# A change to a kernel

A Trainium2 kernel in raw Bass. Each change is traced through the code before it is run; then its result is given, and at the end why.

## The inputs

From the reference program:

~~~python
kernel_name = 'mk_adj_resnorm_d4_adj_r2_8dc669'
~~~

The reference program's inputs, by name, type and shape:

~~~text
x: float32 [32, 256, 256]
adj: float32 [32, 256, 256]
nodemask: bool [32, 256]
L0_gnn_W: float32 [256, 512]
L1_gnn_W1: float32 [256, 256]
L1_gnn_b1: float32 [256]
L1_gnn_W2: float32 [256, 256]
L1_gnn_b2: float32 [256]
L1_gnn_W3: float32 [256, 256]
L1_gnn_b3: float32 [256]
L2_gnn_W_qkv: float32 [256, 1536]
L2_gnn_W_out: float32 [512, 256]
L2_gnn_b_out: float32 [256]
L3_gnn_W_qk: float32 [128, 256]
L3_gnn_W_v: float32 [256, 256]
~~~

## The kernel

This version passes the check below. Parts that the changes do not touch are left out, as marked.

~~~python
from contextlib import ExitStack
import numpy as np
import concourse.bass as bass
from concourse import mybir
F32 = mybir.dt.float32
F32R = mybir.dt.float32r
ALU = mybir.AluOpType
ACT = mybir.ActivationFunctionType
AX = mybir.AxisListType
def graph_blocks_kernel(nc, x_d, adj_d, nodemask, xT_d, adjT_d, w0_d, w123_d, L1_b1, L1_b2, L1_b3, wqkv_d, wout_d,
                        L2_bout, w3_d, out):
    G, N, F = out.shape
    P = 128
    NT = N // P
    FT = F // P
    D = 64
# ... lines 17 to 21 left out
    ADJS = 4
    QK_SCALE = D ** -0.5
    BIG = 2.0 ** 100
    L3C = 2 * D + F
    HALF = 16
    assert (N, F, PAIRS, G % 2) == (256, 256, 4, 0)
    out_d = out.rearrange("g (n p) f -> g p n f", p=P)
    ctx = ExitStack()
    with ctx:
        def sb(name, shape, dt=F32):
            return ctx.enter_context(nc.sbuf_tensor(name, shape, dt))
        def sem(name):
            return ctx.enter_context(nc.semaphore(name))
        def sems(name, n=2):
            return [sem(f"{name}_{i}") for i in range(n)]
# ... lines 37 to 44 left out
        one = sb("one", [1, 1])
        minus_half = sb("minus_half", [P, NT])
        eps = sb("eps", [P, NT])
# ... lines 48 to 59 left out
        xT_sb = sb("xT_sb", [P, 2, FT, N])
# ... lines 61 to 68 left out
        adjT = [sb(f"adjT_{s}", [P, ADJS, NT, N], F32R) for s in "hl"]
# ... lines 70 to 73 left out
        x1_pre = sb("x1_pre", [P, NT, F])
        x1 = sb("x1", [P, NT, F])
# ... lines 76 to 78 left out
        x2_pre = sb("x2_pre", [P, NT, F])
        x2 = sb("x2", [P, NT, F])
# ... lines 81 to 92 left out
        x3_pre = sb("x3_pre", [P, NT, F])
        x3 = sb("x3", [P, NT, F])
        x3T = [sb(f"x3T_{s}", [P, FT, N], F32R) for s in "hl"]
        qkv3 = sb("qkv3", [P, NT, L3C])
        w3_raw = qkv3
        k3 = sb("k3", [P, NT, 2, D], F32R)
        gate_junk = sb("gate_junk", [P, NT, 2, D])
# ... lines 100 to 104 left out
        gate_prob = sb("gate_prob", [1, N])
        gate_col = sb("gate_col", [P, NT])
        x4_pre = sb("x4_pre", [P, NT, F])
        y_sb = sb("y_sb", [P, 2, NT, F])
        wout_raw = y_sb.rearrange("p b t f -> p (b t) f")
# ... lines 110 to 113 left out
            return early_sup if g == 1 else sup
        def hid_of(g):
# ... lines 116 to 121 stand in the diff
        minus_mean = sb("minus_mean", [P, 2, NT])
        centre = sb("centre", [P, 2, NT])
# ... lines 124 to 129 left out
        VALUES = 6
        Y = 4
        X3T = 4
        PROJ3 = 0
        ADJK = 4
        GATE_ROW = 5
        GATE_COL = 5
        SUP = (5, 4, 1)
        HID = (1, 5)
        QK = (3, 6, 1, 0)
# ... lines 140 to 143 left out
        def bank(n):
            return psum[:, n]
        def bank2(n):
            return psum[:, n:n + 2]
# ... lines 148 to 150 left out
        (dma_mask, dma_w3, dma_wqkv, dma_wout, dma_biases) = (
            sem(n) for n in ("dma_mask", "dma_w3", "dma_wqkv", "dma_wout", "dma_biases"))
        dma_x, dma_adj, dma_mask_row, dma_out = (sems(n) for n in ("dma_x", "dma_adj", "dma_mask_row", "dma_out"))
        dma_xT, dma_adjT = sems("dma_xT"), sems("dma_adjT")
# ... lines 155 to 161 stand in the diff
                             "pe_gcn", "pe_x2T", "pe_v", "pe_qk", "pe_scores", "pe_probT", "pe_pv",
                             "pe_y", "pe_x3T", "pe_proj3", "pe_adjk", "pe_gate_row", "pe_gate_col"))
        pe_sup, pe_hid = sems("pe_sup", 3), sems("pe_hid")
        (act_w, act_mask, act_mask_fp, act_xT, act_adjT, act_deg, act_exp_adj, act_minus_big, act_sup0, act_self,
         act_x1_hi, act_x2T, act_v, act_qk, act_exp, act_probT, act_oT, act_x3T, act_qkv3, act_gate_exp,
         act_gate_col) = (
            sem(n) for n in ("act_w", "act_mask", "act_mask_fp", "act_xT", "act_adjT", "act_deg", "act_exp_adj",
                             "act_minus_big", "act_sup0", "act_self", "act_x1_hi", "act_x2T", "act_v", "act_qk",
                             "act_exp", "act_probT", "act_oT", "act_x3T", "act_qkv3", "act_gate_exp",
                             "act_gate_col"))
        act_sup, act_hid, act_hid_hi = sems("act_sup", 3), sems("act_hid"), sems("act_hid_hi")
# ... lines 173 to 186 stand in the diff
            return min(PAIRS * g + p + 1, PAIRS * G)
        def nth2(g, p, i):
            return min(2 * (PAIRS * g + p) + i + 1, 2 * PAIRS * G)
        def live(g):
# ... lines 191 to 213 stand in the diff
            def fetch(dst, src, g, semaphore):
                sp.dma_start(dst[:, g % 2], src[bass.ds(g, 1)].rearrange("g p n f -> (g p) n f")) \
                    .then_inc(semaphore[g % 2], 16)
            def load_x(g):
                fetch(xT_sb, xT_d, g, dma_xT)
# ... lines 219 to 222 left out
            def load_nodes(g):
                fetch(x_sb, x_d, g, dma_x)
                sp.dma_start(mask_row[:, g % 2], nodemask[bass.ds(g, 1)].broadcast_to([P, N])) \
# ... lines 226 to 230 left out
            def load(g):
                reuse(sp, dve_x1_pre, once(g - 2))
                reuse(sp, dve_adjT, once(g - 2))
                reuse(sp, dve_xT, once(g - 2))
                reuse(sp, dve_adj_sum, once(g - 2))
                reuse(sp, act_deg, once(g - 2))
                reuse(sp, dve_extra, once(g - 2))
# ... lines 238 to 243 stand in the diff
                sp.dma_start(out_d[bass.ds(g, 1)].rearrange("g p n f -> (g p) n f"), y_sb[:, b]) \
                    .then_inc(dma_out[b], 16)
            sp.dma_start(mask_all_u8[:, :], nodemask).then_inc(dma_mask, 16)
            load_x(0)
            def load_w0(half):
                sp.dma_start(w0_raw[:, :, (1 - half) * F:(2 - half) * F], w0_d[half]).then_inc(dma_w0[half], 16)
            def load_w123(i):
                sp.dma_start(w123_raw[:, i], w123_d[i]).then_inc(dma_w123[i], 16)
# ... lines 252 to 261 left out
            sp.dma_start(b1_col[:, :], L1_b1.rearrange("(k p) -> p k", p=P), allow_slow_non_contiguous=True) \
                .then_inc(dma_biases, 16)
            sp.dma_start(b2_col[:, :], L1_b2.rearrange("(k p) -> p k", p=P), allow_slow_non_contiguous=True) \
                .then_inc(dma_biases, 16)
            sp.dma_start(b3_row[:, :], L1_b3.rearrange("(a f) -> a f", a=1).broadcast_to([P, F])) \
                .then_inc(dma_biases, 16)
            sp.dma_start(bout_row[:, :], L2_bout.rearrange("(a f) -> a f", a=1).broadcast_to([P, F])) \
# ... lines 269 to 271 left out
            sp.dma_start(wqkv_raw[:, :, :], wqkv_d).then_inc(dma_wqkv, 16)
            sp.dma_start(wout_raw[:, :, :], wout_d).then_inc(dma_wout, 16)
            sp.dma_start(w3_raw[:, :, :], w3_d).then_inc(dma_w3, 16)
# ... lines 275 to 284 stand in the diff
            nc.gpsimd.memset(eps[:, :], LN_EPS)
            nc.gpsimd.memset(minus_half[:, :], -0.5).then_inc(pool_const, 1)
# ... lines 287 to 290 left out
            pool.wait_ge(pool_const, 1)
            def norm_rstd(k, g):
# ... lines 293 to 302 stand in the diff
                        .then_inc(pool_minus[k - 2], 1)
                    pool.wait_ge(pool_minus[k - 2], once(g))
                    pool.wait_ge(pool_rstd[k], once(g))
                    nc.gpsimd.tensor_tensor(centre[:, k - 2], minus_mean[:, k - 2], rstd[:, k], ALU.mult) \
# ... lines 307 to 338 left out
        def _(act):
            def copy(dst, src, scale=1.0):
                return nc.scalar.activation(dst, src, ACT.Copy, scale=scale)
            def weight_hi(dst, src):
                return copy(dst, src).then_inc(act_w, 1)
# ... lines 344 to 350 left out
            def wqkv_hi(k):
                act.wait_ge(dma_wqkv, 16)
                weight_hi(wqkv[0][:, k].rearrange("p i (h d) -> p i h d", d=D),
                          wqkv_raw[:, k].rearrange("p (h i d) -> p i h d", i=3, d=D))
# ... lines 355 to 360 left out
            def masks():
                act.wait_ge(dma_mask, 16)
                copy(mask_all[:, :], mask_all_u8[:, :]).then_inc(act_mask_fp, 1)
# ... lines 364 to 367 left out
            def x_hi(g):
# ... lines 369 to 371 left out
                copy(fT_of(g)[0][:, :, :], xT_sb[:, g % 2]).then_inc(act_xT, 1)
            def adj_hi(g):
# ... lines 374 to 376 left out
                copy(adjT[0][:, g % ADJS], adjT_sb[:, g % 2]).then_inc(act_adjT, 1)
# ... lines 378 to 403 left out
            def sup0_hi(g):
# ... lines 405 to 413 left out
                copy(sup_of(g)[0][:, :, :], halves(bank(SUP0))).then_inc(act_sup0, 1)
            def self_copy(g):
# ... lines 416 to 419 left out
                copy(self_part[:, :, :], halves(bank(SELF))).then_inc(act_self, 1)
            def x1_hi(g):
                if not live(g):
                    return
                act.wait_ge(dve_x[0], once(g))
                copy(fT_of(g)[0][:, :, :], x1[:, :, :]).then_inc(act_x1_hi, 1)
            def sup_hi(layer, g):
# ... lines 427 to 429 left out
                copy(sup_of(g)[0][:, :, :], halves(bank(SUP[layer]))).then_inc(act_sup[layer], 1)
# ... lines 431 to 440 left out
            def hidden_hi(layer, g):
# ... lines 442 to 444 left out
                copy(hidT_of(g)[0][:, :, :], hid_of(g)[:, :, :]).then_inc(act_hid_hi[layer], 1)
            def x2_hi(g):
# ... lines 447 to 449 left out
                copy(x2T[0][:, :, :], halves(bank(X2T))).then_inc(act_x2T, 1)
            def values(g):
# ... lines 452 to 454 left out
                copy(v_sb[:, :, :], bank2(VALUES), scale=MIX).then_inc(act_v, 1)
            def qk_hi(g, p):
# ... lines 457 to 461 left out
                copy(qkT[0][:, p % 2], halves(bank(QK[p]))).then_inc(act_qk, 1)
            def exps(g, p, i):
                if not live(g):
                    return
                act.wait_ge(dve_scores, nth2(g, p, i))
                for h in range(2):
                    last = nc.scalar.activation(prob[:, p % 2, i, h], prob[:, p % 2, i, h], ACT.Exp,
                                                bias=shift[:, p % 2, h, i:i + 1], scale=-1.0,
                                                accum_out=psum_exp[:, p % 2, h, i:i + 1])
                last.then_inc(act_exp, 1)
            def probs_t(g, p, h):
# ... lines 473 to 475 left out
                copy(probT[:, p % 2, h], halves(bank(PROBT[p][h]))).then_inc(act_probT, 1)
            def out_hi(g, p):
# ... lines 478 to 480 left out
                copy(oT[0][:, p], bank(PV[p])[:, 0:N]).then_inc(act_oT, 1)
            def x3_hi(g):
                if not live(g):
                    return
                act.wait_ge(pe_x3T, once(g))
                copy(x3T[0][:, :, :], halves(bank(X3T))).then_inc(act_x3T, 1)
            def tail_qkv(g):
# ... lines 488 to 494 stand in the diff
                act.wait_ge(dve_gate_shift, once(g))
                nc.scalar.activation(gate_exp[:, :], bank(GATE_ROW)[0:1, 0:N], ACT.Exp, bias=gate_shift[:, :],
                                     scale=-1.0, accum_out=gate_sum[:, :]).then_inc(act_gate_exp, 1)
            def gate_column(g):
                if not live(g):
                    return
                act.wait_ge(pe_gate_col, once(g))
                copy(gate_col[:, :], bank(GATE_COL)[:, 0:NT]).then_inc(act_gate_col, 1)
            def norm_apply(k, g):
                if not live(g) or g >= (ACT_X3 if k == 2 else ACT_Y):
                    return
                act.wait_ge(pool_centre[k - 2], once(g))
                if k == 2:
                    reuse(act, dve_x4_pre, once(g - 1))
                if k == 3:
                    reuse(act, dma_out[g % 2], 16 * (g // 2))
                src, dst = ((x3_pre, x3), (x4_pre, y_sb[:, g % 2]))[k - 2]
                for t in range(NT):
                    last = nc.scalar.activation(dst[:, t], src[:, t], ACT.Identity,
                                                bias=centre[:, k - 2, t:t + 1], scale=rstd[:, k, t:t + 1])
                last.then_inc(act_y if k == 3 else act_x3, 1)
            def slot(s):
# ... lines 517 to 538 left out
                norm_apply(3, s - 5)
# ... lines 540 to 550 left out
                norm_apply(2, s - 3)
# ... lines 552 to 554 left out
                x3_hi(s - 3)
# ... lines 556 to 560 left out
                tail_qkv(s - 3)
                out_hi(s - 2, 1)
                qk_hi(s - 1, 1)
            def first_graphs():
# ... lines 565 to 579 left out
                x1_hi(0)
                degrees(1)
# ... lines 582 to 590 stand in the diff
                sup_hi(1, 0)
                wqkv_hi(1)
# ... lines 593 to 661 left out
                probs_t(1, 0, 0)
# ... lines 663 to 671 stand in the diff
                exps(1, 3, 0)
# ... lines 673 to 676 left out
                tail_qkv(0)
# ... lines 678 to 711 left out
                norm_apply(2, 1)
                exps(2, 2, 0)
                exps(2, 2, 1)
                x3_hi(1)
# ... lines 716 to 722 left out
                tail_qkv(1)
                qk_hi(3, 1)
            def last_graphs():
# ... lines 726 to 730 left out
                norm_apply(3, G - 4)
# ... lines 732 to 746 left out
                x3_hi(G - 2)
# ... lines 748 to 754 stand in the diff
                probs_t(G - 1, 2, 1)
                probs_t(G - 1, 3, 0)
# ... lines 757 to 768 stand in the diff
                slot(s)
            last_graphs()
        @block.vector
        def _(dve):
            V_ = nc.vector
            def f32(ap):
                return ap.bitcast(F32)
            def lo(dst, src, hi_part):
                return V_.tensor_tensor(dst, src, f32(hi_part), ALU.subtract)
            def weight_lo(dst, src, hi_part, number, last=True):
                dve.wait_ge(act_w, number)
                step = lo(dst, src, hi_part)
                if last:
                    step.then_inc(dve_w, 1)
            def wqkv_lo(k):
                for i in range(3):
                    weight_lo(wqkv[1][:, k, i].rearrange("p (h d) -> p h d", d=D),
                              wqkv_raw[:, k].rearrange("p (h i d) -> p i h d", i=3, d=D)[:, i],
                              wqkv[0][:, k, i].rearrange("p (h d) -> p h d", d=D), W_QKV + k, last=i == 2)
# ... lines 788 to 792 left out
            def wout_lo():
# ... lines 794 to 802 stand in the diff
                    return
# ... lines 804 to 807 left out
                if k == 2:
# ... lines 809 to 835 stand in the diff
                dve.wait_ge(act_xT, once(g))
                lo(fT_of(g)[1][:, :, :], xT_sb[:, g % 2], fT_of(g)[0][:, :, :]).then_inc(dve_xT, 1)
            def adj_lo(g):
# ... lines 839 to 841 left out
                lo(adjT[1][:, g % ADJS], adjT_sb[:, g % 2], adjT[0][:, g % ADJS]).then_inc(dve_adjT, 1)
            def degrees(g):
# ... lines 844 to 846 left out
                V_.tensor_scalar(rdeg[:, :], deg[:, :], DEG_EPS, None, ALU.max).then_inc(dve_deg, 1)
                dve.wait_ge(dve_deg, once(g))
                V_.reciprocal(rdeg[:, :], rdeg[:, :]).then_inc(dve_rdeg, 1)
            def adj_sum(g):
# ... lines 851 to 853 left out
                V_.tensor_tensor(exp_adj[:, :, :], exp_adj[:, :, :], adj_sb[:, g % 2], ALU.add) \
                    .then_inc(dve_adj_sum, 1)
            def adj_extra(g):
# ... lines 857 to 861 left out
                reuse(dve, dve_prob, nth2(g - 2, 3, 1))
                dve.wait_ge(dve_adj_sum, once(g))
                for t in range(NT):
                    last = V_.scalar_tensor_tensor(out=extra[:, g % 2, t], in0=mask_row[:, g % 2],
# ... lines 866 to 868 left out
            def sup0_lo(g):
# ... lines 870 to 872 left out
                lo(sup_of(g)[1][:, :, :], halves(bank(SUP0)), sup_of(g)[0][:, :, :]).then_inc(dve_sup0, 1)
# ... lines 874 to 884 left out
            def relu_residual(g):
# ... lines 886 to 889 left out
                V_.scalar_tensor_tensor(out=x1_pre[:, :, :], in0=x1_pre[:, :, :], scalar=0.0, in1=x_sb[:, g % 2],
                                        op0=ALU.max, op1=ALU.add).then_inc(dve_x1_pre, 1)
            def bias_sum(dst, src, row):
                return V_.tensor_tensor(dst, src, row[:, :].unsqueeze(1).broadcast_to([P, NT, F]), ALU.add)
            def x1_bias(g):
# ... lines 895 to 898 left out
                bias_sum(x1_b3[:, :, :], x1[:, :, :], b3_row).then_inc(dve_x1_b3, 1)
            def x2_bias(g):
                if not live(g):
                    return
                bias_sum(x2_bout[:, g % 2], x2[:, :, :], bout_row).then_inc(dve_x2_bout, 1)
            def x1_lo(g):
# ... lines 905 to 907 left out
                lo(fT_of(g)[1][:, :, :], x1[:, :, :], fT_of(g)[0][:, :, :]).then_inc(dve_x1_lo, 1)
            def sup_lo(layer, g):
# ... lines 910 to 912 left out
                lo(sup_of(g)[1][:, :, :], halves(bank(SUP[layer])), sup_of(g)[0][:, :, :]).then_inc(dve_sup[layer], 1)
            def hidden_lo(layer, g):
# ... lines 915 to 917 left out
                lo(hidT_of(g)[1][:, :, :], hid_of(g)[:, :, :], hidT_of(g)[0][:, :, :]).then_inc(dve_hid[layer], 1)
# ... lines 919 to 924 left out
            def x2_lo(g):
# ... lines 926 to 928 left out
                lo(x2T[1][:, :, :], halves(bank(X2T)), x2T[0][:, :, :]).then_inc(dve_x2T, 1)
            def qk_lo(g, p):
# ... lines 931 to 933 left out
                lo(qkT[1][:, p % 2], halves(bank(QK[p])), qkT[0][:, p % 2]).then_inc(dve_qk, 1)
            def scores(g, p, i):
# ... lines 936 to 939 left out
                for h in range(2):
                    last = V_.tensor_tensor_reduce(
                        out=prob[:, p % 2, i, h], in0=bank(SCORES[p] + h)[:, i * N:(i + 1) * N],
                        in1=minus_big[:, g % 2, i], scale=-QK_SCALE, scalar=3.0e38, op0=ALU.add, op1=ALU.min,
                        accum_out=shift[:, p % 2, h, i:i + 1])
                last.then_inc(dve_scores, 1)
            def recip_sums(g, p):
# ... lines 947 to 950 left out
                V_.reciprocal(rsum[:, p % 2], psum_exp[:, p % 2]).then_inc(dve_rsum, 1)
            def probs(g, p, h):
# ... lines 953 to 956 left out
                for i in range(NT):
                    last = V_.scalar_tensor_tensor(out=prob[:, p % 2, i, h], in0=prob[:, p % 2, i, h],
                                                   scalar=rsum[:, p % 2, h, i:i + 1], in1=extra[:, g % 2, i],
                                                   op0=ALU.mult, op1=ALU.add)
                last.then_inc(dve_prob, 1)
            def out_lo(g, p):
# ... lines 963 to 965 left out
                lo(oT[1][:, p], bank(PV[p])[:, 0:N], oT[0][:, p]).then_inc(dve_oT, 1)
            def attention_out(g):
# ... lines 968 to 972 left out
                V_.tensor_tensor(x3_pre[:, :, :], halves(bank(Y)), x2_bout[:, g % 2], ALU.add) \
                    .then_inc(dve_x3_pre, 1)
            def x3_lo(g):
                if not live(g):
                    return
                dve.wait_ge(act_x3T, once(g))
                lo(x3T[1][:, :, :], halves(bank(X3T)), x3T[0][:, :, :]).then_inc(dve_x3T, 1)
# ... lines 980 to 989 stand in the diff
                dve.wait_ge(pe_adjk, once(g))
# ... lines 991 to 997 stand in the diff
                if not live(g):
                    return
                dve.wait_ge(pe_gate_row, once(g))
                V_.tensor_reduce(gate_shift[:, :], bank(GATE_ROW)[0:1, 0:N], AX.X, ALU.min).then_inc(dve_gate_shift, 1)
            def gate_probs(g):
                if not live(g):
                    return
                dve.wait_ge(act_gate_exp, once(g))
                V_.reciprocal(gate_rsum[:, :], gate_sum[:, :]).then_inc(dve_gate_rsum, 1)
                dve.wait_ge(dve_gate_rsum, once(g))
                V_.tensor_scalar(gate_prob[:, :], gate_exp[:, :], gate_rsum[:, :], None, ALU.mult) \
                    .then_inc(dve_gate_prob, 1)
            def tail_out(g):
# ... lines 1011 to 1021 stand in the diff
                scores(s - 4, 0, 0)
# ... lines 1023 to 1025 left out
                gate_maximum(s - 6)
                x1_bias(s - 3)
                out_lo(s - 5, 3)
                gate_probs(s - 6)
# ... lines 1030 to 1054 left out
                norm_apply(1, s - 3)
# ... lines 1056 to 1062 left out
                norm_apply(0, s - 2)
# ... lines 1064 to 1066 left out
                x3_lo(s - 5)
# ... lines 1068 to 1074 left out
                tail_k(s - 5)
# ... lines 1076 to 1080 left out
                x2_bias(s - 3)
                qk_lo(s - 3, 1)
                tail_gate(s - 5)
                adj_extra(s - 2)
            def first_graphs():
# ... lines 1086 to 1091 left out
                degrees(0)
                aggregate(0)
# ... lines 1094 to 1102 stand in the diff
                degrees(1)
                sup0_lo(1)
# ... lines 1105 to 1115 left out
                norm_apply(0, 1)
# ... lines 1117 to 1119 left out
                sup_lo(2, 0)
                x1_lo(1)
# ... lines 1122 to 1129 stand in the diff
                x2_lo(0)
                adj_lo(2)
# ... lines 1132 to 1150 left out
                x2_bias(0)
# ... lines 1152 to 1156 left out
                norm_apply(0, 2)
# ... lines 1158 to 1165 left out
                norm_apply(1, 1)
# ... lines 1167 to 1170 left out
                x2_bias(1)
# ... lines 1172 to 1183 left out
            def last_graphs():
# ... lines 1185 to 1229 left out
                x3_lo(G - 4)
                adj_sum(G - 1)
                x2_bias(G - 2)
# ... lines 1233 to 1237 left out
                tail_k(G - 4)
# ... lines 1239 to 1246 left out
                tail_gate(G - 4)
# ... lines 1248 to 1252 left out
                gate_maximum(G - 4)
                gate_probs(G - 4)
# ... lines 1255 to 1271 left out
                norm_stats(1, G - 1)
                norm_mean(1, G - 1)
# ... lines 1274 to 1279 stand in the diff
                x2_lo(G - 1)
                scores(G - 2, 3, 0)
                norm_mean(3, G - 4)
                scores(G - 2, 3, 1)
                x3_lo(G - 3)
# ... lines 1285 to 1294 left out
                tail_k(G - 3)
# ... lines 1296 to 1298 left out
                tail_gate(G - 3)
# ... lines 1300 to 1303 left out
                gate_maximum(G - 3)
# ... lines 1305 to 1309 left out
                gate_probs(G - 3)
# ... lines 1311 to 1318 left out
                norm_apply(2, G - 2)
# ... lines 1320 to 1322 left out
                x3_lo(G - 2)
                norm_stats(3, G - 3)
                probs(G - 1, 2, 0)
                probs(G - 1, 2, 1)
                recip_sums(G - 1, 3)
# ... lines 1328 to 1356 stand in the diff
                norm_apply(3, G - 1)
            first_graphs()
# ... lines 1359 to 1362 left out
        def _(pe):
            mm = nc.tensor.matmul
# ... lines 1365 to 1368 left out
            def product(dst, terms, passes=ALL, opens=True, closes=True):
                steps = [(left[a], right[b]) for left, right in terms for a, b in passes]
                for n, (left, right) in enumerate(steps):
                    last = mm(dst, left, right, start=opens and n == 0, stop=closes and n == len(steps) - 1)
# ... lines 1373 to 1376 left out
            def block_of(i, size=P):
                return slice(i * size, (i + 1) * size)
            def transpose_tiles(dst, src):
                for r in range(2):
                    for t in range(2):
                        last = nc.tensor.transpose(dst[:, r * N + t * P:r * N + (t + 1) * P],
                                                   src[:, t, block_of(r)], ident[:, :])
                return last
            def keep_busy(free_bank, count):
                for _ in range(count):
                    nc.tensor.transpose(bank(free_bank)[:, 0:P], ident[:, :], ident[:, :])
            def nodes_product(dst, left, right, part, late=LEFT_LATE):
                for t in range(NT):
                    last = product(dst[:, t * F:(t + 1) * F],
                                   [(cut(left, A, k, block_of(t)), cut(right, A, k)) for k in range(FT)],
# ... lines 1392 to 1396 left out
            def mask_columns():
                pe.wait_ge(act_mask_fp, 1)
                for t in range(NT):
                    last = nc.tensor.transpose(bank(MASK)[:, t * G:(t + 1) * G], mask_all[:, block_of(t)],
# ... lines 1401 to 1493 left out
            def x2_transpose(g):
                if not live(g):
                    return
                pe.wait_ge(dve_x[1], once(g))
                transpose_tiles(bank(X2T), x2).then_inc(pe_x2T, 1)
# ... lines 1499 to 1516 left out
            def qk(g, p):
# ... lines 1518 to 1523 left out
                else:
# ... lines 1525 to 1527 left out
                    if p == 2:
                        reuse(pe, act_oT, nth(g - 1, p))
                        reuse(pe, dve_oT, nth(g - 1, p))
                    if p == 0:
                        pe.wait_ge(act_x2T, once(g))
                for i in range(2):
                    last = product(bank(QK[p])[:, i * N:(i + 1) * N],
                                   [(cut(wqkv, A, k, i, block_of(p)), cut(x2T, A, k)) for k in range(FT)])
                last.then_inc(pe_qk, 1)
            def scores(g, p):
# ... lines 1538 to 1542 left out
                else:
                    pe.wait_ge(dve_qk, nth(g, p))
                    if p == 0:
                        reuse(pe, act_probT, nth2(g - 1, p + 2, 1))
                    if p == 1:
                        reuse(pe, dve_oT, nth(g - 1, p))
                    if p == 3:
                        pe.wait_ge(act_probT, nth2(g, p - 3, 1))
                    if p == 2:
                        reuse(pe, act_gate_col, once(g - 2))
                        pe.wait_ge(dve_x2_pre, once(g + 1))
                for n, (left, right) in enumerate(ALL):
                    for i in range(NT):
                        for h in range(2):
                            rows = slice(h * D, (h + 1) * D)
                            last = mm(bank(SCORES[p] + h)[:, i * N:(i + 1) * N],
                                      qkT[left][rows, p % 2, 0, block_of(i)], qkT[right][rows, p % 2, 1],
                                      start=n == 0 and i == 0, stop=n == 2 and i == NT - 1)
                last.then_inc(pe_scores, 1)
            def probs_t(g, p, h):
# ... lines 1563 to 1566 left out
                else:
# ... lines 1568 to 1571 left out
                        pe.wait_ge(act_qk, nth(g + 1, p - 2))
                        pe.wait_ge(dve_qk, nth(g + 1, p - 2))
                    if p == 0 and h == 0:
                        pe.wait_ge(act_v, once(g))
                    if p == 3 and h == 1:
                        reuse(pe, act_qkv3, once(g - 1))
                transpose_tiles(bank(PROBT[p][h]), prob[:, p % 2, :, h]).then_inc(pe_probT, 1)
            def attend(g, p):
                if not live(g):
                    return
                if (p, g) == (2, 30):
# ... lines 1583 to 1595 left out
                for k in range(NT):
                    for h in range(2):
                        last = mm(bank(PV[p])[h * D:(h + 1) * D, 0:N], v_sb[:, k, (2 * p + h) * D:(2 * p + h + 1) * D],
                                  probT[:, p % 2, h, k], start=k == 0, stop=k == NT - 1)
                last.then_inc(pe_pv, 1)
            def project_out(g, part):
# ... lines 1602 to 1610 left out
                for t in range(NT):
                    last = product(bank(Y)[:, t * F:(t + 1) * F],
                                   [(cut(oT, A, p, block_of(t)), cut(wout, A, p)) for p in ((0, 1, 2), (3,))[part]],
# ... lines 1614 to 1616 left out
            def x3_transpose(g):
                if not live(g):
# ... lines 1619 to 1625 stand in the diff
                if part == HI:
                    weights(g, W_LAST)
                    pe.wait_ge(act_x3T, once(g))
                    pe.wait_ge(dve_scores, nth2(g + 1, 3, 1))
                else:
                    pe.wait_ge(dve_x3T, once(g))
                for t in range(NT):
                    last = product(bank(PROJ3 + t)[:, 0:L3C],
                                   [(cut(x3T, A, k, block_of(t)), cut(w3, A, k)) for k in range(FT)],
                                   LEFT_LATE[part], opens=part == HI, closes=part == LO)
                if part == LO:
                    last.then_inc(pe_proj3, 1)
            def tail_adj_k(g):
                if not live(g):
                    return
                pe.wait_ge(dve_k3, once(g))
                for t in range(NT):
                    at = t * P
                    for k in range(NT):
                        mm(bank(ADJK)[:, at:at + 2 * D], adjT[0][:, g % ADJS, k, block_of(t)],
                           k3[:, k].rearrange("p a d -> p (a d)"), start=k == 0, stop=False)
                    for k in range(NT):
                        last = mm(bank(ADJK)[:, at:at + D], adjT[1][:, g % ADJS, k, block_of(t)], k3[:, k, 0],
                                  start=False, stop=k == NT - 1)
                last.then_inc(pe_adjk, 1)
            def gate_row(g):
                if not live(g):
                    return
                pe.wait_ge(dve_gate, once(g))
                for t in range(NT):
                    last = nc.tensor.transpose(bank(GATE_ROW)[0:1, t * P:(t + 1) * P], minus_gate[:, t:t + 1],
                                               ident[:, :])
                last.then_inc(pe_gate_row, 1)
            def gate_column(g):
                if not live(g):
                    return
                pe.wait_ge(dve_gate_prob, once(g))
                pe.wait_ge(act_gate_exp, once(g))
                pe.wait_ge(dve_x2_pre, once(g + 3))
                for t in range(NT):
                    last = nc.tensor.transpose(bank(GATE_COL)[:, t:t + 1], gate_prob[:, block_of(t)], one[:, :])
                last.then_inc(pe_gate_col, 1)
            def slot(s):
                hidden(0, s - 2, HI)
                tail_adj_k(s - 5)
# ... lines 1671 to 1679 left out
                gate_row(s - 5)
# ... lines 1681 to 1709 left out
                x3_transpose(s - 4)
                qk(s - 2, 0)
                tail_project(s - 4, HI)
# ... lines 1713 to 1828 left out
            def last_graphs():
# ... lines 1830 to 1865 left out
                x3_transpose(G - 3)
                qk(G - 1, 0)
                tail_project(G - 3, HI)
                tail_project(G - 3, LO)
# ... lines 1870 to 1877 left out
                tail_adj_k(G - 3)
                attend(G - 2, 2)
                attend(G - 2, 3)
                gate_row(G - 3)
# ... lines 1882 to 1890 left out
                scores(G - 1, 3)
# ... lines 1892 to 1920 stand in the diff
            pe.wait_ge(pool_ident, 2)
            keep_busy(7, 5)
            mask_columns()
            keep_busy(7, 13)
# ... lines 1925 to 1928 left out
_INS = ["x", "adj", "nodemask", "xT", "adjT", "w0", "w123", "L1_gnn_b1", "L1_gnn_b2", "L1_gnn_b3", "wqkv", "wout",
        "L2_gnn_b_out", "w3"]
def kernel(**inputs):
# ... lines 1932 to 1939 left out
    inputs["adjT"] = by_partition(inputs["adj"].transpose(0, 2, 1))
# ... lines 1941 to 1957 left out
~~~

## The check

Each version is built for the chip and then run in the instruction-level simulator with its race detector on. The run must end, and the outputs must be finite and agree with the reference within bounds. A version can fail by a data race, a semaphore race, a deadlock, NaN or inf, wrong values, a read of memory that it has not written, or a refusal by the build. The simulator fills memory that was never written with NaN and refuses most reads of bytes that still belong to an earlier tile.

## Change 1, to the kernel above

~~~diff
--- before.py
+++ after.py
@@ -116,6 +116,13 @@
             return x3_pre if g == 1 else hid
         def hidT_of(g):
             return early_hidT if g == 1 else hidT
+        last_qkv3 = xT_sb.rearrange("p b k n -> p b (k n)")[:, :, 0:L3C]
+        def x3_of(g):
+            return x1 if g == G - 1 else x3
+        def qkv3_of(g):
+            return last_qkv3 if g == G - 1 else qkv3
+        def x4_of(g):
+            return x2_pre if g == G - 1 else x4_pre
         bn = sb("bn", [P, 4, NT, 6])
         mv = sb("mv", [P, 4, NT, 2])
         rstd = sb("rstd", [P, 4, NT])
@@ -155,7 +162,7 @@
         pool_const, pool_ident = sem("pool_const"), sem("pool_ident")
         pool_var, pool_rstd = sems("pool_var", 4), sems("pool_rstd", 4)
         pool_minus, pool_centre = sems("pool_minus"), sems("pool_centre")
-        act_x3, act_y = sem("act_x3"), sem("act_y")
+        act_x3, act_y, act_last_qk = sem("act_x3"), sem("act_y"), sem("act_last_qk")
         (pe_mask, pe_w0, pe_w3, pe_xT, pe_adjT, pe_sup0, pe_self, pe_agg, pe_gcn, pe_x2T, pe_v,
          pe_qk, pe_scores, pe_probT, pe_pv, pe_y, pe_x3T, pe_proj3, pe_adjk, pe_gate_row, pe_gate_col) = (
             sem(n) for n in ("pe_mask", "pe_w0", "pe_w3", "pe_xT", "pe_adjT", "pe_sup0", "pe_self", "pe_agg",
@@ -173,14 +180,15 @@
         (dve_w, dve_xT, dve_adjT, dve_deg, dve_rdeg, dve_adj_sum, dve_extra, dve_sup0, dve_agg, dve_x1_pre,
          dve_x1_b3, dve_x1_lo, dve_x2_pre, dve_x2_bout, dve_x2T, dve_qk, dve_scores, dve_rsum, dve_prob, dve_oT,
          dve_x3_pre, dve_x3T, dve_k3_hi, dve_k3, dve_gate,
-         dve_gate_shift, dve_gate_rsum, dve_gate_prob, dve_x4_pre, dve_y) = (
+         dve_gate_shift, dve_gate_rsum, dve_gate_prob, dve_x4_pre) = (
             sem(n) for n in ("dve_w", "dve_xT", "dve_adjT", "dve_deg", "dve_rdeg", "dve_adj_sum", "dve_extra",
                              "dve_sup0", "dve_agg", "dve_x1_pre", "dve_x1_b3", "dve_x1_lo", "dve_x2_pre",
                              "dve_x2_bout", "dve_x2T", "dve_qk", "dve_scores", "dve_rsum", "dve_prob", "dve_oT",
                              "dve_x3_pre", "dve_x3T", "dve_k3_hi", "dve_k3", "dve_gate", "dve_gate_shift",
-                             "dve_gate_rsum", "dve_gate_prob", "dve_x4_pre", "dve_y"))
+                             "dve_gate_rsum", "dve_gate_prob", "dve_x4_pre"))
         dve_sup, dve_hid, dve_x = sems("dve_sup", 3), sems("dve_hid"), sems("dve_x", 3)
         dve_bn, dve_mv = sems("dve_bn", 4), sems("dve_mv", 4)
+        dve_last_y = sem("dve_last_y")
         def once(g):
             return min(g + 1, G)
         def nth(g, p):
@@ -191,23 +199,22 @@
             return 0 <= g < G
         def loaded(g):
             return 16 * (g // 2 + 1)
+        def place_of(k, g):
+            return 1 if (k, g) == (3, G - 1) else k
         def x3_done(eng, g):
             if g < ACT_X3:
                 reuse(eng, act_x3, once(g))
             else:
                 eng.wait_ge(dve_x[2], g - ACT_X3 + 1)
         def y_done(eng, g):
-            if g < ACT_Y:
-                reuse(eng, act_y, once(g))
-            else:
-                eng.wait_ge(dve_y, g - ACT_Y + 1)
+            reuse(eng, act_y, once(g))
         def reuse(eng, semaphore, n):
             if n > 0:
                 eng.wait_ge(semaphore, n)
         W0, W1, W2, W3TH, W_QKV, W_OUT, W_LAST = 1, 3, 4, 5, 6, 8, 9
         BIAS_DMAS = 4
         FIRST, LAST = 5, G + 1
-        ACT_X3, ACT_Y = G - 2, G - 3
+        ACT_X3, ACT_Y = G - 3, G - 1
         block = ctx.enter_context(nc.Block())
         @block.sync
         def _(sp):
@@ -238,6 +245,10 @@
                 reuse(sp, act_minus_big, once(g - 2))
                 load_x(g)
                 load_rest(g)
+            def store_last(t):
+                sp.wait_ge(dve_last_y, t + 1)
+                sp.dma_start(out_d[G - 1:G, :, t:t + 1].rearrange("g p n f -> (g p) n f"), y_sb[:, (G - 1) % 2, t:t + 1]) \
+                    .then_inc(dma_out[(G - 1) % 2], 16)
             def store(g):
                 b = g % 2
                 y_done(sp, g)
@@ -275,10 +286,12 @@
             for k in range(2, G + 6):
                 if live(k):
                     load(k)
-                if live(k - 6):
+                if 0 <= k - 6 < G - 1:
                     store(k - 6)
+            store_last(0)
+            store_last(1)
             for b in range(2):
-                sp.wait_ge(dma_out[b], 16 * (G // 2))
+                sp.wait_ge(dma_out[b], 16 * (G // 2 + b))
         @block.gpsimd
         def _(pool):
             nc.gpsimd.memset(one[:, :], 1.0)
@@ -293,10 +306,11 @@
                 if not live(g):
                     return
                 pool.wait_ge(dve_mv[k], once(g))
-                nc.gpsimd.tensor_tensor(mv[:, k, :, 1], mv[:, k, :, 1], eps[:, :], ALU.add) \
+                at = place_of(k, g)
+                nc.gpsimd.tensor_tensor(mv[:, at, :, 1], mv[:, at, :, 1], eps[:, :], ALU.add) \
                     .then_inc(pool_var[k], 1)
                 pool.wait_ge(pool_var[k], once(g))
-                nc.gpsimd.tensor_tensor(rstd[:, k], mv[:, k, :, 1], minus_half[:, :], ALU.pow) \
+                nc.gpsimd.tensor_tensor(rstd[:, at], mv[:, at, :, 1], minus_half[:, :], ALU.pow) \
                     .then_inc(pool_rstd[k], 1)
                 if k >= 2 and g < (ACT_X3, ACT_Y)[k - 2]:
                     nc.gpsimd.tensor_scalar(minus_mean[:, k - 2], mv[:, k, :, 0], -1.0, None, ALU.mult) \
@@ -488,7 +502,11 @@
                 if not live(g):
                     return
                 act.wait_ge(pe_proj3, once(g))
-                copy(qkv3[:, :, :], bank2(PROJ3)[:, :, 0:L3C]).then_inc(act_qkv3, 1)
+                if g == G - 1:
+                    copy(qkv3_of(g)[:, :, 0:2 * D], bank2(PROJ3)[:, :, 0:2 * D]).then_inc(act_last_qk, 1)
+                    copy(qkv3_of(g)[:, :, 2 * D:L3C], bank2(PROJ3)[:, :, 2 * D:L3C]).then_inc(act_qkv3, 1)
+                else:
+                    copy(qkv3_of(g)[:, :, :], bank2(PROJ3)[:, :, 0:L3C]).then_inc(act_qkv3, 1)
             def gate_exps(g):
                 if not live(g):
                     return
@@ -582,9 +600,9 @@
                 w123_hi(2)
                 adj_exp(1)
                 sup_hi(0, 0)
-                wqkv_hi(0)
                 hidden(0, 0)
                 hidden_hi(0, 0)
+                wqkv_hi(0)
                 adj_hi(2)
                 x_hi(2)
                 degrees(2)
@@ -663,9 +681,9 @@
                 probs_t(1, 0, 1)
                 probs_t(1, 1, 0)
                 probs_t(1, 1, 1)
-                exps(1, 2, 0)
                 x2_hi(2)
                 norm_apply(2, 0)
+                exps(1, 2, 0)
                 x3_hi(0)
                 x1_hi(3)
                 exps(1, 2, 1)
@@ -748,7 +766,6 @@
                 exps(G - 1, 3, 0)
                 values(G - 1)
                 exps(G - 1, 3, 1)
-                tail_qkv(G - 2)
                 out_hi(G - 1, 0)
                 out_hi(G - 1, 1)
                 probs_t(G - 1, 2, 0)
@@ -757,12 +774,15 @@
                 probs_t(G - 1, 3, 1)
                 out_hi(G - 1, 2)
                 out_hi(G - 1, 3)
+                norm_apply(3, G - 3)
+                tail_qkv(G - 2)
+                x3_hi(G - 1)
+                tail_qkv(G - 1)
                 gate_exps(G - 2)
                 gate_column(G - 2)
-                x3_hi(G - 1)
-                tail_qkv(G - 1)
                 gate_exps(G - 1)
                 gate_column(G - 1)
+                norm_apply(3, G - 2)
             masks()
             first_graphs()
             for s in range(FIRST, LAST):
@@ -794,9 +814,9 @@
                 weight_lo(wout[1][:, :, :], wout_raw[:, :, :], wout[0][:, :, :], W_OUT)
             def w3_lo():
                 weight_lo(w3[1][:, :, :], w3_raw[:, :, :], w3[0][:, :, :], W_LAST)
-            def norm_sums(k, src):
+            def norm_sums(k, g, src):
                 for t in range(NT):
-                    last = V_.bn_stats(out=bn[:, k, t], in_=src[:, t])
+                    last = V_.bn_stats(out=bn[:, place_of(k, g), t], in_=src[:, t])
                 last.then_inc(dve_bn[k], 1)
             def norm_stats(k, g):
                 if not live(g):
@@ -809,27 +829,31 @@
                     dve.wait_ge(dve_x3_pre, once(g))
                 if k == 3:
                     dve.wait_ge(dve_x4_pre, once(g))
-                norm_sums(k, (x1_pre, x2_pre, x3_pre, x4_pre)[k])
+                norm_sums(k, g, (x1_pre, x2_pre, x3_pre, x4_of(g))[k])
             def norm_mean(k, g):
                 if not live(g):
                     return
                 dve.wait_ge(dve_bn[k], once(g))
                 for t in range(NT):
-                    last = V_.bn_aggr(out=mv[:, k, t], in_=bn[:, k, t])
+                    last = V_.bn_aggr(out=mv[:, place_of(k, g), t], in_=bn[:, place_of(k, g), t])
                 last.then_inc(dve_mv[k], 1)
             def norm_apply(k, g):
                 if not live(g):
                     return
                 dve.wait_ge(pool_rstd[k], once(g))
-                src, dst = ((x1_pre, x1), (x2_pre, x2), (x3_pre, x3), (x4_pre, y_sb[:, g % 2]))[k]
-                if k == 2:
+                at = place_of(k, g)
+                src, dst = ((x1_pre, x1), (x2_pre, x2), (x3_pre, x3_of(g)), (x4_of(g), y_sb[:, g % 2]))[k]
+                if k == 2 and g < G - 1:
                     dve.wait_ge(dve_x4_pre, once(g - 1))
                 if k == 3:
                     dve.wait_ge(dma_out[g % 2], 16 * (g // 2))
                 for t in range(NT):
-                    last = V_.tensor_scalar(dst[:, t], src[:, t], mv[:, k, t, 0:1], rstd[:, k, t:t + 1],
+                    last = V_.tensor_scalar(dst[:, t], src[:, t], mv[:, at, t, 0:1], rstd[:, at, t:t + 1],
                                             ALU.subtract, ALU.mult)
-                last.then_inc(dve_y if k == 3 else dve_x[k], 1)
+                    if k == 3:
+                        last.then_inc(dve_last_y, 1)
+                if k < 3:
+                    last.then_inc(dve_x[k], 1)
             def x_lo(g):
                 if not live(g):
                     return
@@ -980,10 +1004,14 @@
             def tail_k(g):
                 if not live(g):
                     return
-                dve.wait_ge(act_qkv3, once(g))
-                V_.tensor_copy(k3[:, :, 0], qkv3[:, :, D:2 * D]).then_inc(dve_k3_hi, 1)
+                if g == G - 1:
+                    dve.wait_ge(act_last_qk, 1)
+                else:
+                    dve.wait_ge(act_qkv3, once(g))
+                keys = qkv3_of(g)[:, :, D:2 * D]
+                V_.tensor_copy(k3[:, :, 0], keys).then_inc(dve_k3_hi, 1)
                 dve.wait_ge(dve_k3_hi, once(g))
-                lo(k3[:, :, 1], qkv3[:, :, D:2 * D], k3[:, :, 0]).then_inc(dve_k3, 1)
+                lo(k3[:, :, 1], keys, k3[:, :, 0]).then_inc(dve_k3, 1)
             def tail_gate(g):
                 if not live(g):
                     return
@@ -991,7 +1019,7 @@
                 for t in range(NT):
                     last = V_.tensor_tensor_reduce(
                         out=gate_junk[:, t], in0=bank(ADJK)[:, t * P:(t + 1) * P].rearrange("p (a d) -> p a d", a=2),
-                        in1=qkv3[:, t, 0:D].unsqueeze(1).broadcast_to([P, 2, D]), scale=-QK_SCALE, scalar=0.0,
+                        in1=qkv3_of(g)[:, t, 0:D].unsqueeze(1).broadcast_to([P, 2, D]), scale=-QK_SCALE, scalar=0.0,
                         op0=ALU.mult, op1=ALU.add, accum_out=minus_gate[:, t:t + 1])
                 last.then_inc(dve_gate, 1)
             def gate_maximum(g):
@@ -1011,11 +1039,14 @@
                 if not live(g):
                     return
                 dve.wait_ge(act_gate_col, once(g))
-                y_done(dve, g - 1)
+                if g == G - 1:
+                    dve.wait_ge(act_qkv3, once(g))
+                else:
+                    y_done(dve, g - 1)
                 x3_done(dve, g)
                 for t in range(NT):
-                    last = V_.scalar_tensor_tensor(out=x4_pre[:, t], in0=qkv3[:, t, 2 * D:L3C],
-                                                   scalar=gate_col[:, t:t + 1], in1=x3[:, t],
+                    last = V_.scalar_tensor_tensor(out=x4_of(g)[:, t], in0=qkv3_of(g)[:, t, 2 * D:L3C],
+                                                   scalar=gate_col[:, t:t + 1], in1=x3_of(g)[:, t],
                                                    op0=ALU.mult, op1=ALU.add)
                 last.then_inc(dve_x4_pre, 1)
             def slot(s):
@@ -1094,9 +1125,9 @@
                 relu_residual(0)
                 norm_stats(0, 0)
                 norm_mean(0, 0)
+                norm_apply(0, 0)
                 adj_lo(1)
                 adj_sum(0)
-                norm_apply(0, 0)
                 w123_lo(0)
                 adj_extra(0)
                 x1_lo(0)
@@ -1122,8 +1153,8 @@
                 gcn_out(0)
                 norm_stats(1, 0)
                 norm_mean(1, 0)
+                norm_apply(1, 0)
                 wout_lo()
-                norm_apply(1, 0)
                 degrees(2)
                 adj_sum(1)
                 sup_lo(0, 1)
@@ -1274,6 +1305,7 @@
                 qk_lo(G - 2, 3)
                 tail_out(G - 4)
                 norm_apply(1, G - 1)
+                norm_apply(2, G - 3)
                 norm_stats(3, G - 4)
                 scores(G - 2, 2, 0)
                 scores(G - 2, 2, 1)
@@ -1328,29 +1360,27 @@
                 norm_mean(3, G - 3)
                 probs(G - 1, 3, 0)
                 probs(G - 1, 3, 1)
-                tail_k(G - 2)
                 out_lo(G - 1, 0)
                 out_lo(G - 1, 1)
-                tail_gate(G - 2)
+                x2_bias(G - 1)
                 out_lo(G - 1, 2)
                 out_lo(G - 1, 3)
-                gate_maximum(G - 2)
-                x2_bias(G - 1)
-                norm_apply(3, G - 3)
-                gate_probs(G - 2)
                 attention_out(G - 1)
                 norm_stats(2, G - 1)
                 norm_mean(2, G - 1)
+                norm_apply(2, G - 1)
+                tail_k(G - 2)
+                x3_lo(G - 1)
+                tail_gate(G - 2)
+                gate_maximum(G - 2)
+                tail_k(G - 1)
+                gate_probs(G - 2)
+                tail_gate(G - 1)
+                gate_maximum(G - 1)
                 tail_out(G - 2)
-                norm_apply(2, G - 1)
-                x3_lo(G - 1)
+                gate_probs(G - 1)
                 norm_stats(3, G - 2)
                 norm_mean(3, G - 2)
-                tail_k(G - 1)
-                tail_gate(G - 1)
-                gate_maximum(G - 1)
-                gate_probs(G - 1)
-                norm_apply(3, G - 2)
                 tail_out(G - 1)
                 norm_stats(3, G - 1)
                 norm_mean(3, G - 1)
@@ -1619,7 +1649,7 @@
                     return
                 pe.wait_ge(dve_scores, nth2(g + 1, 2, 1))
                 x3_done(pe, g)
-                transpose_tiles(bank(X3T), x3).then_inc(pe_x3T, 1)
+                transpose_tiles(bank(X3T), x3_of(g)).then_inc(pe_x3T, 1)
             def tail_project(g, part):
                 if not live(g):
                     return
@@ -1892,29 +1922,26 @@
                 values(G - 1, HI)
                 x3_transpose(G - 2)
                 values(G - 1, LO)
-                tail_project(G - 2, HI)
-                tail_project(G - 2, LO)
                 attend(G - 1, 0)
                 attend(G - 1, 1)
                 probs_t(G - 1, 2, 0)
                 probs_t(G - 1, 2, 1)
                 probs_t(G - 1, 3, 0)
                 probs_t(G - 1, 3, 1)
-                tail_adj_k(G - 2)
                 attend(G - 1, 2)
                 attend(G - 1, 3)
-                gate_row(G - 2)
                 project_out(G - 1, HI)
                 project_out(G - 1, LO)
+                tail_project(G - 2, HI)
+                tail_project(G - 2, LO)
+                x3_transpose(G - 1)
+                tail_adj_k(G - 2)
+                tail_project(G - 1, HI)
+                gate_row(G - 2)
+                tail_project(G - 1, LO)
+                keep_busy(7, 4)
+                tail_adj_k(G - 1)
                 gate_column(G - 2)
-                keep_busy(7, 25)
-                x3_transpose(G - 1)
-                keep_busy(7, 3)
-                tail_project(G - 1, HI)
-                tail_project(G - 1, LO)
-                keep_busy(7, 10)
-                tail_adj_k(G - 1)
-                keep_busy(7, 2)
                 gate_row(G - 1)
                 keep_busy(7, 11)
                 gate_column(G - 1)
~~~

### Trace

1. The diff, in its order.
- Aliases for the last graph: `last_qkv3` over `xT_sb`, `x3_of` giving `x1`, `x4_of` giving `x2_pre`.
- Semaphores: `act_last_qk` and `dve_last_y` added, `dve_y` removed.
- `place_of(3, G-1)` is 1, which selects the slot in `bn`, `mv`, `rstd`. `ACT_X3` becomes G-3 and `ACT_Y` becomes G-1.
- Sync: `store_last(t)` stores the last graph in two pieces. The final waits become `16 * (G // 2 + b)`.
- Pool: `norm_rstd` uses `at`.
- Activation: `tail_qkv(G-1)` is split in two. `wqkv_hi(0)` and `exps(1, 2, 0)` move. The tail is reordered, with `norm_apply(3, G-3)` and `norm_apply(3, G-2)` added.
- Vector: norms use `place_of`, `tail_k`, `tail_gate` and `tail_out` use the aliases, two applies move early at the start, `norm_apply(2, G-3)` is added, and the tail is reordered.
- PE: `x3_transpose` reads `x3_of(g)`. The tail is reordered, and `x3_transpose(G-1)` now stands before `tail_adj_k(G-2)`. Banks 0, 1, 4 and 5 are involved.

2. Do the output counts agree? Take G = 32. Parity 1 has ordinary stores for 1, 3, ..., 29, which is 15 stores and 240. `norm_apply(3, 31)` waits for `16 * (31 // 2)` = 240. Two last stores bring it to 272, and the final wait for b = 1 is `16 * 17` = 272. Parity 0 has 16 stores, 256, and waits for 256. Each full count is used, so these close.

3. Does `x3_done` still count properly? `dve_x[2]` gets 1 from G-3, 2 from G-2, 3 from G-1, and the wait is `g - ACT_X3 + 1`, giving the same 1, 2, 3. The added `norm_apply(2, G-3)` waits for `dve_x4_pre` at `once(G-4)`, given by `tail_out(G-4)` two lines above it. This closes. `act_y` reaches G-1 with graph G-2, and nobody waits for more.

4. Who wrote or still reads the aliased bytes? `x1`: `x1_lo` follows `act.wait_ge(dve_x[0])` and the hi copy, and the later graph chain passes through both before `norm_apply(2, G-1)`. `x2_pre`: its last readers are Vector's norm 1 of G-1, whose `x2` feeds everything before `tail_out(G-1)`. `xT_sb`: `last_qkv3` is [P, 2, 384] inside [P, 2, 512]. The loads of G-2 and G-1 and their hi/lo reads precede the projections by data dependence. `tail_out(G-1)` adds `act_qkv3` for the value columns, and `tail_k` waits on `act_last_qk` for columns 0 to 127. These close.

5. Place 1 for the last norm: norm 1 of G-1 is applied before `norm_apply(2, G-1)`, so its `mv` and `rstd` are dead by `norm_stats(3, G-1)`. Place 3 of G-2 stays for the scalar-engine apply. This closes.

6. Is `x3T` free for G-1? PE issues `tail_project(G-2, HI)` and `LO`, then `x3_transpose(G-1)`. Matmuls complete in program order, as the Trainium skill's TensorE page says, so `pe_x3T` at G proves that the readers of `x3T` are done before `x3_hi(G-1)` and `x3_lo(G-1)` write. `k3` also closes: `tail_k(G-1)` stands after `tail_gate(G-2)`, which waits for `pe_adjk` at G-1.

7. Bank 4 in the new tail. The constants are `X3T = 4`, `ADJK = 4`, `Y = 4`. Is the Y read finished before `x3_transpose(G-1)`? That transpose waits for `dve_x[2]` at 3, and `attention_out(G-1)` precedes that apply with its own norm chain. That part closes.

8. Is X3T of G-1 read out before ADJK of G-2 is written? PE order is `x3_transpose(G-1)`, `tail_adj_k(G-2)`. The only wait in the latter is `pe.wait_ge(dve_k3, once(g))`, for G = 32 the value 31. Vector order is `tail_k(G-2)`, `x3_lo(G-1)`, `tail_gate(G-2)`. So `dve_k3` reaches 31 in `tail_k(30)`, before `x3_lo(31)` is issued.
`x3_lo(31)` reads `halves(bank(X3T))` after `act_x3T` at 32. On the scalar engine `x3_hi(31)` reads the same bank after `tail_qkv(30)`. `tail_k(30)` depends on that `tail_qkv(30)` (`act_qkv3` at 31), not on `x3_hi(31)`. Nothing makes PE wait for `act_x3T` at 32 or `dve_x3T` at 32 until `tail_project(G-1, HI)` and `LO`, which come after `tail_adj_k(G-2)`.

9. Do the bytes overlap? `tail_adj_k` writes `bank(ADJK)[:, at:at + 2 * D]` for at = 0 and 128, columns 0 to 255 on all partitions. The transposes fill columns 0 to 511 of bank 4. The write therefore lands on transposed x3 that both readers still need. The Trainium skill's PSUM page also calls a PE write beside another engine's read of one bank and quadrant a collision.

10. Could another route order them? In an earlier slot, `tail_adj_k(s-5)` precedes `x3_transpose(s-4)`, and the next `dve_k3` comes after that graph's own `x3_lo`, so `dve_k3` protected the bank. The new interleaving takes k3 of G-2 with X3T of G-1, so the protection is lost. No printed wait replaces it.

11. Bank 5, briefly. PE now runs `gate_column(G-2)` then `gate_row(G-1)`, both in bank 5. `gate_row` waits only for `dve_gate` at G. Vector issues `tail_gate(G-1)` before `tail_out(G-2)`, the call that waits for `act_gate_col`. The scalar read `bank(GATE_COL)[:, 0:NT]` of G-2 is then unordered against the transpose into row 0. A second gap of the same kind.

12. Deadlock in the new tail? Scalar `tail_qkv(G-2)`, `x3_hi(G-1)`, `tail_qkv(G-1)` follow PE's order, and Vector supplies k3 and x3T in the needed order, so progress continues. The forecast is an unordered PE write in bank 4 against the scalar and vector reads of X3T, reported by the detector before any comparison of values.

Verdict before the run: it fails with a data race (chance of passing: 4 in 100).

### Result

The version deadlocked.

~~~text
DeadlockException: Deadlock detected!
simulate(): machine quiescent with 23 timeline(s) still parked — deadlock:
  core 0 I-10584: parked on SemWait { wait: SyncWait { sync_type: semaphore, id: 181, ant_name: Some("act_oT"), wait_mode: sem_ge_imm, wait_value: Some(127), wait_reg: None }, receive_overhead_ns: 7 }
  core 0 I-1251: parked on SemWait { wait: SyncWait { sync_type: semaphore, id: 236, ant_name: Some("dve_mv_2"), wait_mode: sem_ge_imm, wait_value: Some(32), wait_reg: None }, receive_overhead_ns: 35 }
  core 0 I-23632: parked on SemWait { wait: SyncWait { sync_type: semaphore, id: 183, ant_name: Some("act_qkv3"), wait_mode: sem_ge_imm, wait_value: Some(31), wait_reg: None }, receive_overhead_ns: 29 }
[cut]
~~~

## Trying a fix

The printed part of the cut message shows waits for `act_oT` 127, `dve_mv_2` 32 and `act_qkv3` 31. Vector cannot be in `tail_k(30)`: `norm_mean(2, 31)` stands before it and would have given 32. So 31 is PE's, in `probs_t(31, 3, 1)`: `reuse(pe, act_qkv3, once(g - 1))`. `tail_qkv(30)` gives it after `pe_proj3` 31, but the change moved `tail_project(30)` behind that call. 127 is likely `out_lo(31, 2)`, starved behind it. The repair can wait for the preceding projection in the new order, graph 29's, count 30; moving the projections back would undo the reordering. Steps 8 and 11 hold: bank 4 needs `dve_x3T` at 32 before `tail_adj_k(30)`, bank 5 needs `act_gate_col` at 31 before `gate_row(31)`.

~~~diff
--- before.py
+++ after.py
@@ -1605,5 +1605,5 @@
                         pe.wait_ge(act_v, once(g))
                     if p == 3 and h == 1:
-                        reuse(pe, act_qkv3, once(g - 1))
+                        reuse(pe, act_qkv3, min(once(g - 1), G - 2))
                 transpose_tiles(bank(PROBT[p][h]), prob[:, p % 2, :, h]).then_inc(pe_probT, 1)
             def attend(g, p):
@@ -1670,4 +1670,6 @@
                     return
                 pe.wait_ge(dve_k3, once(g))
+                if g == G - 2:
+                    pe.wait_ge(dve_x3T, G)
                 for t in range(NT):
                     at = t * P
@@ -1683,4 +1685,6 @@
                     return
                 pe.wait_ge(dve_gate, once(g))
+                if g == G - 1:
+                    pe.wait_ge(act_gate_col, G - 1)
                 for t in range(NT):
                     last = nc.tensor.transpose(bank(GATE_ROW)[0:1, t * P:(t + 1) * P], minus_gate[:, t:t + 1],
~~~

`tail_qkv(29)` gives 30 without the moved projections, so PE reaches them. Before they write banks 0 and 1, `project_out(31)` needs the last attention outputs, which come after the probability copies. `x3_lo(31)` precedes `tail_gate(30)`, and `gate_column(30)` precedes `gate_row(31)` on PE, so neither new wait closes a cycle. The risk is in left-out waits of `attend` and `project_out`, and in banks that the earlier projection's waits used to protect. Chance of passing: 77 in 100.

The patched version passed the check.

The run confirms that count 30 ends the deadlock and that the two added waits close no cycle; no run tested either wait alone, and the patched version was not run on a chip. It cures the fault. It gives up overlap: `tail_adj_k(30)` now follows `x3_lo(31)`, and `gate_row(31)` follows the scalar copy of the gate column. The forecast's ordering through `project_out(31)` is a guess at left-out lines. The printed lines show no further place to mend.

## Why change 1 failed

The deciding rule comes from the code: on an in-order queue a wait cannot precede the work that its increment depends on. What protected these lines before the change was the order of calls: both `tail_project(G - 2, ...)` calls and `tail_qkv(G - 2)` stood before the last transpose of the probabilities. A chip would hang too; the Trainium skill's page on debugging hangs names unsatisfiable semaphore waits as a cause.

The trace in hindsight. Step 12 went wrong. It said "Scalar `tail_qkv(G-2)`, `x3_hi(G-1)`, `tail_qkv(G-1)` follow PE's order" and tested only the calls after the attention block. It never listed the waits inside the calls that `tail_project(G - 2, HI)` had moved past, though the one in `probs_t` is printed.

It also forecast the race first, though the deadlock is certain and stops PE before `x3_transpose(G - 1)`.

Steps 8 to 10 (bank 4) and step 11 (bank 5) rest on printed lines and look sound as second faults. No run reached them without the added waits, so none showed them. The counts in steps 2 and 3 hold.

To carry over. When a producer call is moved later on an in-order queue, evaluate with real graph numbers every wait inside the calls it now follows, and trace each awaited increment back to see whether it needs the moved call.
